# A change to a kernel

A Trainium2 kernel in raw Bass. Each change is traced through the code before it is run; then its result is given, and at the end why.

## The inputs

From the reference program:

~~~python
kernel_name = 'mk_macaron_d1_jaxref_r4_a49bb4'
_drawn_inputs = setup_inputs
def setup_inputs(seed: int=0):
    np.random.seed(seed)
    _w = jnp.asarray
    def _L0_attn_setup():
        import jax, jax.numpy as jnp
        import numpy as np
        B, T, D, H = (4, 512, 256, 16)
        HD = D // H
        EPS = 1e-05
        NEG = 10000000000.0
        key = jax.random.key(seed)
        k1, k2, k3 = jax.random.split(key, 3)
        return {'target': jax.random.normal(k1, (B, T, D), dtype=jnp.float32), 'w_qkv': jax.random.normal(k2, (D, 3 * D), dtype=jnp.float32) * 0.02, 'w_proj': jax.random.normal(k3, (D, D), dtype=jnp.float32) * (0.02 / np.sqrt(24.0)), 'b_proj': jnp.zeros((D,), dtype=jnp.float32), 'ln_gamma': jnp.ones((D,), dtype=jnp.float32), 'ln_beta': jnp.zeros((D,), dtype=jnp.float32)}
    _L0_attn_in = _L0_attn_setup()
    def _L0_ffn_setup():
        import jax, jax.numpy as jnp
        import numpy as np
        B, T, D_IN, D_OUT = (4, 512, 256, 256)
        N_EXPERTS, N_ACTIVE = (8, 2)
        key = jax.random.key(seed)
        k1, k2, k3, k4, k5 = jax.random.split(key, 5)
        s_in = 1.0 / np.sqrt(D_IN)
        x = jax.random.normal(k1, (B, T, D_IN), dtype=jnp.float32)
        w_router = jax.random.uniform(k2, (N_EXPERTS, D_IN), jnp.float32, -s_in, s_in)
        b_router = jax.random.uniform(k3, (N_EXPERTS,), jnp.float32, -s_in, s_in)
        w_experts = jax.random.uniform(k4, (N_EXPERTS, D_OUT, D_IN), jnp.float32, -s_in, s_in)
        b_experts = jax.random.uniform(k5, (N_EXPERTS, D_OUT), jnp.float32, -s_in, s_in)
        return {'x': x, 'w_router': w_router, 'b_router': b_router, 'w_experts': w_experts, 'b_experts': b_experts}
    _L0_ffn_in = _L0_ffn_setup()
    _d = {'L0_attn_target': _L0_attn_in['target'], 'L0_attn_w_qkv': _L0_attn_in['w_qkv'], 'L0_attn_w_proj': _L0_attn_in['w_proj'], 'L0_attn_b_proj': _L0_attn_in['b_proj'], 'L0_attn_ln_gamma': _L0_attn_in['ln_gamma'], 'L0_attn_ln_beta': _L0_attn_in['ln_beta'], 'L0_ffn_w_router': _L0_ffn_in['w_router'], 'L0_ffn_b_router': _L0_ffn_in['b_router'], 'L0_ffn_w_experts': _L0_ffn_in['w_experts'], 'L0_ffn_b_experts': _L0_ffn_in['b_experts']}
    _x0 = _d['L0_attn_target']
    _d['L0_attn_target'] = jax.random.normal(jax.random.fold_in(jax.random.key(seed), 1), (4, 1024, 256), dtype=_x0.dtype)
    del _x0
    return _d
def setup_inputs(seed=0):
    import zlib
    import numpy as np
    out = dict(_drawn_inputs(seed))
    spreads = {'L0_attn_b_proj': (0.0, 0.1),
     'L0_attn_ln_gamma': (1.0, 0.2),
     'L0_attn_ln_beta': (0.0, 0.1)}
    factors = {'L0_attn_w_qkv': 8.0, 'L0_attn_w_proj': 8.0}
    for name, (base, spread) in spreads.items():
        noise = np.random.default_rng([zlib.crc32(name.encode()), seed]).standard_normal(out[name].shape)
        drawn = base * np.exp(spread * noise) if base else spread * noise
        out[name] = jnp.asarray(drawn.astype(out[name].dtype))
    for name, factor in factors.items():
        out[name] = (out[name] * factor).astype(out[name].dtype)
    return out
~~~

## The kernel

This version passes the check below. Parts that the changes do not touch are left out, as marked.

~~~python
from contextlib import ExitStack
import concourse.bass as bass
import numpy as np
from concourse import mybir
F32 = mybir.dt.float32
F32R = mybir.dt.float32r
BF16 = mybir.dt.bfloat16
ALU = mybir.AluOpType
ACT = mybir.ActivationFunctionType
AX = mybir.AxisListType
ds = bass.ds
P = 128
BATCH, SEQ, D = 4, 1024, 256
TOK = BATCH * SEQ
NT = TOK // P
DK = D // P
NE = 8
HEADS, HD = 16, 16
CH = 512
TPC = CH // P
NCH = TOK // CH
EPS = 1e-5
GH = 4
HGS = HEADS // GH
NG = BATCH * HGS
KT = SEQ // P
SLOT = 32
SCALE = HD ** -0.5
MASKED = -1.0e30
ROWS = 6 * HD
MROWS = ROWS + 3
PARTS = ((0, 3), (3, 2), (5, 1))
EPIECES = NE * D // CH
WBANKS = 1 + EPIECES * DK
FIRST = (12, 22, 33, 36)
CREDIT = 8
def at(events):
    return max(events, 0) + CREDIT if isinstance(events, int) else events + CREDIT
class Group:
    def __init__(self, turn, u):
        self.turn, self.u = turn, u
        self.n = 3 * turn + u
    def __add__(self, k):
        return Group(self.turn + (self.u + k) // 3, (self.u + k) % 3)
# ... lines 45 to 48 left out
def build(nc, x, w_qkv, w_proj, b_proj, ln_gamma, ln_beta, w_router, b_router, w_experts, b_experts, out):
# ... lines 50 to 52 left out
    s.q_parts = nc.dram_tensor("q_parts", (3, D, TOK), BF16).ap()
    s.k_parts = nc.dram_tensor("k_parts", (3, D, TOK), BF16).ap()
    s.att_num = nc.dram_tensor("att_num", (D, TOK), F32).ap()
    s.att_rec = nc.dram_tensor("att_rec", (HEADS, TOK), F32).ap()
# ... lines 57 to 63 left out
    with ExitStack() as ctx:
        def sb(name, shape, dt=F32, scope=ctx):
            return scope.enter_context(nc.sbuf_tensor(name, shape, dt))
# ... lines 67 to 76 left out
        s.before = sb("before", [P, TPC * NE, NE])
# ... lines 78 to 83 left out
        s.banks = [ctx.enter_context(nc.psum_tensor(f"bank{n}", [P, CH], F32)) for n in range(8)]
# ... lines 85 to 89 left out
            def _(sp):
                front.sync(sp)
                for one in back.every:
                    sp.sem_inc(one, CREDIT)
                back.sync(sp)
            @block.gpsimd
            def _(pool):
                front.gpsimd(pool)
                back.gpsimd(pool)
            @block.scalar
            def _(act):
                front.scalar(act)
                back.scalar(act)
            @block.tensor
            def _(pe):
                front.tensor(pe)
                back.tensor(pe)
            @block.vector
            def _(dve):
                front.vector(dve)
                back.vector(dve)
def ffn(nc, s, ctx, a, first):
    tag = "a" if first else "c"
    offset = s.behind_v if first else s.v_at
    def sb(name, shape, dt=F32):
        nonlocal offset
        here, size = offset, int(np.prod(shape[1:])) * (2 if dt == BF16 else 4)
        offset += -(-size // 32) * 32
        return nc.alloc_sbuf_tensor_at(f"{tag}_{name}", shape, dt, offset=here)
    every = []
    def sem(name):
        every.append(ctx.enter_context(nc.semaphore(f"{tag}_{name}")))
        return every[-1]
    q = Signals()
    if first:
        def once(name):
            return ctx.enter_context(nc.semaphore(name))
        q.x_in = [once(f"x_in{n}") for n in range(3)]
        q.experts_in = [once(f"experts_in{n}") for n in range(EPIECES)]
        q.router_in, q.bias_in, q.qk_in, q.v_in = once("router_in"), once("bias_in"), once("qk_in"), once("v_in")
        q.later_in = once("later_in")
        q.consts, q.bias_zero, q.bias_step, q.bias_placed = once("consts"), once("bias_zero"), once("bias_step"), once("bias_placed")
        q.w_turned, q.w_hi, q.w_lo, q.wqk_hi, q.wqk_lo = once("w_turned"), once("w_hi"), once("w_lo"), once("wqk_hi"), once("wqk_lo")
    q.normed_stats, q.normed_aggr, q.std_done = sem("normed_stats"), sem("normed_aggr"), sem("std_done")
    q.rstd_done, q.norm_ready, q.xh_ready = sem("rstd_done"), sem("norm_ready"), sem("xh_ready")
# ... lines 135 to 206 left out
    def slots(engine, slot):
        slot(0, 0, 0)
        with engine.Fori(0, pairs) as i:
            for u in range(1, 3):
                slot(2 * i + u, u % 2, i + u // 2)
        for c in range(1 + 2 * pairs, last_slot + 1):
            slot(c, c % 2, c // 2)
    def takes_first(c, n):
        return first and isinstance(c, int) and c == NCH - 1 and n < FIRST[0] // TPC
    def exists(c):
        return not isinstance(c, int) or 0 <= c < NCH
    def tiles(c):
        return ds(TPC * c, TPC)
    def norm_stats(dve, src, m, st_, mv_, n_st, n_ag):
        for t in range(TPC):
            last = dve.bn_stats(st_[:, t, :], src(t))
        last.then_inc(n_st, 1)
        dve.wait_ge(n_st, at(m + 1))
        dve.sem_inc(q.apart, 1)
        for t in range(TPC):
            last = dve.bn_aggr(mv_[:, t, :], st_[:, t, :])
        last.then_inc(n_ag, 1)
    def norm_scale(dve, m, mv_, std_, out_ln, n_sd, n_rc, n_rd):
        dve.wait_ge(n_sd, at(m + 1))
        dve.reciprocal(out_ln[:, :, 0:1], std_[:]).then_inc(n_rc, 1)
        dve.wait_ge(n_rc, at(m + 1))
        dve.scalar_tensor_tensor(out=out_ln[:, :, 1:2], in0=mv_[:, :, 0:1], scalar=-1.0, in1=out_ln[:, :, 0:1],
                                 op0=ALU.mult, op1=ALU.mult).then_inc(n_rd, 1)
    def std_of(act, m, mv_, std_, n_ag, n_sd):
        act.wait_ge(n_ag, at(m + 1))
        act.activation(std_[:], mv_[:, :, 1:2], ACT.Sqrt, bias=s.eps[:, 0:1]).then_inc(n_sd, 1)
    def normalize(act, dst, src, ln_, done):
        for t in range(TPC):
            last = act.activation(dst[:, t, :], src(t), ACT.Identity, scale=ln_(t, 0), bias=ln_(t, 1))
        last.then_inc(done, 1)
    def row(c, t):
        return ds(TPC * c + t, 1)
    def xs_tile(m):
        return lambda t: s.xs[:, row(m, t), :].rearrange("p a d -> p (a d)")
    def ln2_of(m):
        return lambda t, n: s.ln2[:, row(m, t), n:n + 1].rearrange("p a b -> p (a b)")
    def transpose_chunk(dst, src):
        for h in range(DK):
            for t in range(TPC):
                last = nc.tensor.transpose(dst[h][:, t * P:(t + 1) * P], src[:, t, h * P:(h + 1) * P], s.ident[:])
        return last
    def pair_product(out_, w, wcols, xv, xcols, x_moves):
        steps = [(a, b, h) for h in range(DK) for a, b in ((0, 0), (0, 1), (1, 0))]
        for n, (a, b, h) in enumerate(steps):
            wa, xa_ = w[a][:, h, wcols], xv[b][:, h, xcols]
            last = nc.tensor.matmul(out_, wa if x_moves else xa_, xa_ if x_moves else wa,
                                    start=(n == 0), stop=(n == len(steps) - 1))
        return last
    def ring_wait(pe, c, i):
        if i >= 4:
            pe.wait_ge(q.combined, at(32 * c + 2 * (i - 3) if exists(c) else 32 * NCH))
            if not exists(c):
                pe.wait_ge(q.qk_rest, at(4 * (c - 2) + (i - 16) + 1))
        else:
            pe.wait_ge(q.combined, at(32 * (c - 1) + 2 * (13 + i)))
            if first:
                pe.wait_ge(q.qk_rest, at(4 * (c - 2) + i + 1))
    def sync(sp):
        if first:
            def load_x(n, lo, hi):
                sp.dma_start(s.xs[:, lo * TPC:hi * TPC, :], s.x_in[:, lo * TPC:hi * TPC, :]).then_inc(q.x_in[n], 16)
# ... lines 273 to 291 left out
        def load_attention(m, par):
            cols = ds(CH * m, CH)
            sp.wait_ge(q.att_ready, at(m - 1))
            loaded = (q.num_loaded0, q.num_loaded1)[par]
            sp.dma_start(num[par][:], s.att_num[:, cols].rearrange("(k p) n -> p k n", p=P)).then_inc(loaded, 16)
            for h in range(DK):
                rows = s.att_rec[h * KT:(h + 1) * KT, cols].unsqueeze(1).broadcast_to([KT, HD, CH])
                sp.dma_start(rec[par][:, h, :], rows).then_inc(loaded, 16)
        def store_parts(m):
            for j in range(4):
                dst = (s.q_parts, s.k_parts)[j // 2]
                sp.wait_ge(q.qk_lo, at(4 * m + j + 1))
                sp.dma_start(dst[:, (j % 2) * P:(j % 2 + 1) * P, ds(CH * m, CH)].rearrange("a p n -> p a n"),
                             part[j][:]).then_inc(q.stored[j], 16)
        def slot(c, par, nth):
            if first:
                if isinstance(c, int) and c == NCH:
                    sp.wait_ge(q.ffn_bank, at(16 * NCH))
                    a.load(sp, Group(0, 1))
                if isinstance(c, int) and c == NCH - 2:
                    for j in range(4):
                        sp.wait_ge(q.stored[j], at(16 * (SEQ // CH)))
# ... lines 314 to 322 left out
            def lead(early, block):
                if (early, block) == (1, 0):
                    sp.wait_ge(a.v_copied, at(NG))
                    for u in range(3):
                        sp.wait_ge(a.stored[u], at(16 * GH * HGS))
                        sp.wait_ge(a.rec_stored[u], at(16 * GH * HGS))
                    load_attention(0, 0)
                    load_attention(1, 1)
                if (early, block) == (0, -1):
                    load_attention(2, 0)
# ... lines 333 to 338 left out
    def gpsimd(pool):
# ... lines 340 to 350 left out
        def clear_masks():
            for par in range(2):
                pool.memset(mask[par][:], 0.0).then_inc(q.mask_zero, 1)
        def add_tiles(c, which):
            for t in which:
                pool.wait_ge(q.combined, at(8 * (TPC * c + t) + 8))
                pool.sem_inc(q.apart, 1)
                pool.tensor_tensor(s.xs[:, row(c, t), :].rearrange("p a d -> p (a d)"), acc[t % 2][0][:],
                                   acc[t % 2][1][:], ALU.add).then_inc(q.x_ready, 1)
        def low_parts(m):
            for j in range(4):
                pool.wait_ge(q.qk_mid, at(4 * m + j + 1))
                pool.tensor_tensor(part[j][:, 2, :], rest[j % 2][:], part[j][:, 1, :],
                                   ALU.subtract).then_inc(q.qk_lo, 1)
        def add_bias(m):
            pool.wait_ge(q.resid_ready, at(m + 1))
            pool.wait_ge(q.xa_ready, at(2 * m))
            wide = s.bproj[:].unsqueeze(1).broadcast_to([P, TPC, D])
            pool.tensor_tensor(residb[:], resid[:], wide, ALU.add).then_inc(q.resid_bias, 1)
        def shift_x(m):
            pool.wait_ge(q.x2_ready, at(m))
            pool.sem_inc(q.apart, 1)
            pool.tensor_tensor(xb[:], s.xs[:, tiles(m), :], s.beta[:].unsqueeze(1).broadcast_to([P, TPC, D]),
                               ALU.add).then_inc(q.x_shifted, 1)
        def affine_add(m):
            pool.wait_ge(q.y_ready, at(m + 1))
            pool.tensor_tensor(yg[:], yn[:], s.gamma[:].unsqueeze(1).broadcast_to([P, TPC, D]),
                               ALU.mult).then_inc(q.scaled, 1)
            pool.wait_ge(q.scaled, at(m + 1))
            pool.wait_ge(q.x_shifted, at(m + 1))
            pool.sem_inc(q.apart, 1)
            pool.tensor_tensor(s.xs[:, tiles(m), :], yg[:], xb[:], ALU.add).then_inc(q.x2_ready, 1)
        def slot(c, par, nth):
            if first:
                if exists(c):
                    add_tiles(c, range(TPC))
                if exists(c - 1):
                    low_parts(c - 1)
                if isinstance(c, int) and c == NCH - 2:
                    a.ready_group0(pool)
            else:
# ... lines 392 to 401 left out
            def lead(early, block):
                if (early, block) == (0, 2):
                    clear_masks()
                if (early, block) == (1, 4):
                    pool.wait_ge(a.expd, at(a.nexp * (NG - 2)))
                    shift_x(0)
                if (early, block) == (1, 6):
                    add_bias(0)
                if (early, block) == (0, 3):
                    add_bias(1)
                if (early, block) == (0, 4):
                    shift_x(1)
# ... lines 414 to 416 left out
        slots(pool, slot)
        if first:
            pool.wait_ge(q.qk_bank, at(4 * NCH))
    def scalar(act):
        def weights_hi(banks):
            for k in banks:
                act.wait_ge(q.w_turned, k + 1)
                if k == 0:
                    src, dst = ring[0][:, 0:DK * NE], s.wr[0][:].rearrange("p k e -> p (k e)")
                else:
                    n, half = divmod(k - 1, DK)
                    src, dst = ring[k % 4][:], s.we[0][:, half, n * CH:(n + 1) * CH]
                act.activation(dst, src, ACT.Copy).then_inc(q.w_hi, 1)
        def split_hi(m, par):
            act.wait_ge(q.turned, at(m + 1))
            act.wait_ge(q.ffn_bank, at(16 * (m - 1)))
            for h in range(DK):
                act.activation(xt[par][0][:, h, :], pt[h][:], ACT.Copy).then_inc(q.hi_ready, 1)
        def logits_out(m):
            act.wait_ge(q.router_done, at(m + 1))
            act.wait_ge(q.logits_turned, at(m))
            act.activation(logits_t[:], pr[0:NE, :], ACT.Identity, bias=s.brouter[:, 0:1]).then_inc(q.logits_ready, 1)
        def mask_out(m, par):
            act.wait_ge(q.mask_turned, at(m + 1))
            act.wait_ge(q.bias_done, at(2 * (m - 1)))
            act.activation(mask_t[par][:], pr_b[:], ACT.Copy).then_inc(q.maskt_ready, 1)
        def bias_out(c, pair):
            act.wait_ge(q.bias_done, at(2 * c + pair + 1))
            act.wait_ge(q.combined, at(8 * (TPC * (c - 1) + 2 * pair + 2)))
            act.activation(ybias[pair][:].rearrange("p t d -> p (t d)"), pb[:], ACT.Copy).then_inc(q.bias_ready, 1)
        def spread(m):
            std_of(act, m, mv, std, q.normed_aggr, q.std_done)
        def norm(m):
            act.wait_ge(q.norm_ready, at(m + 1))
            act.wait_ge(q.turned, at(m))
            act.sem_inc(q.apart, 1)
            normalize(act, xh, xs_tile(m), lambda t, n: ln[:, t, n:n + 1], q.xh_ready)
        def norm2(m):
            std_of(act, m, mv2, std2, q.aggr2, q.std2)
            act.wait_ge(q.norm2, at(m + 1))
            act.wait_ge(q.turned2, at(m))
            act.sem_inc(q.apart, 1)
            normalize(act, xh2, xs_tile(m), ln2_of(m), q.xh2_ready)
        def split2(m):
            act.wait_ge(q.turned2, at(m + 1))
            act.wait_ge(q.v_bank, at(2 * m))
            act.wait_ge(q.qk_bank, at(4 * m))
            act.wait_ge(q.lo2_ready, at(m))
            for h in range(DK):
                act.activation(xt2[:, h, :], pt[h][:], ACT.Copy)
                last = act.activation(xt2r[0][:, h, :], pt[h][:], ACT.Copy)
            last.then_inc(q.hi2_ready, 1)
        def v_out(m):
            for pair in range(2):
                act.wait_ge(q.v_bank, at(2 * m + pair + 1))
                act.sem_inc(q.apart, 1)
                act.activation(s.v_all[:, ds(TPC * m + 2 * pair, 2), :], pt[pair][:].rearrange("p (t d) -> p t d", d=D),
                               ACT.Copy).then_inc(q.v_ready, 1)
        def qk_hi(m, j):
            act.wait_ge(q.qk_bank, at(4 * m + j + 1))
            act.wait_ge(q.stored[j], at(16 * m))
            act.activation(part[j][:, 0, :], ring[j][:], ACT.Copy).then_inc(q.qk_hi, 1)
        def qk_mid(m, j):
            act.wait_ge(q.qk_rest, at(4 * m + j + 1))
            act.activation(part[j][:, 1, :], rest[j % 2][:], ACT.Copy).then_inc(q.qk_mid, 1)
        def residual(m):
            act.wait_ge(q.resid_bias, at(m))
            act.sem_inc(q.apart, 1)
            normalize(act, resid, xs_tile(m), ln2_of(m), q.resid_ready)
        def norm3(m):
            std_of(act, m, mv3, std3, q.aggr3, q.std3)
            act.wait_ge(q.norm3, at(m + 1))
            act.wait_ge(q.scaled, at(m))
            normalize(act, yn, lambda t: xa[:, t, :], lambda t, n: ln3[:, t, n:n + 1], q.y_ready)
        def slot(c, par, nth):
            if exists(c):
                bias_out(c, 0)
            if first and exists(c - 1):
                norm2(c - 1)
            if not first and exists(c + 2):
                norm3(c + 2)
            if exists(c + 1):
                split_hi(c + 1, 1 - par)
                logits_out(c + 1)
            if exists(c):
                bias_out(c, 1)
            if first and exists(c - 1):
                split2(c - 1)
                v_out(c - 1)
            if not first and exists(c + 3):
                residual(c + 3)
            if exists(c + 2):
                spread(c + 2)
            if exists(c + 1):
                mask_out(c + 1, 1 - par)
            if exists(c + 2):
                norm(c + 2)
            if first and exists(c - 1):
                for j in (0, 2):
                    qk_hi(c - 1, j)
                    qk_hi(c - 1, j + 1)
                    qk_mid(c - 1, j)
                    qk_mid(c - 1, j + 1)
        if first:
            act.dma_start(wr_in[:], s.w_router).then_inc(q.router_in, 16)
            act.dma_start(be_in[:], s.b_experts).then_inc(q.bias_in, 16)
            act.dma_start(s.brouter[:], s.b_router).then_inc(q.router_in, 16)
            act.dma_start(wqk_in, s.w_qk).then_inc(q.qk_in, 16)
            act.dma_start(s.wv[:], s.w_v).then_inc(q.v_in, 16)
            act.wait_ge(q.consts, 3)
            act.activation(unused[:], s.eps[:, 0:1], ACT.Sqrt)
            weights_hi((0,))
            spread(0)
            norm(0)
            weights_hi(range(1, 5))
            split_hi(0, 0)
            weights_hi(range(5, WBANKS))
            act.wait_ge(q.router_in, 2 * 16)
            act.sem_inc(q.apart, 1)
            logits_out(0)
            act.wait_ge(q.qk_in, 16)
            act.activation(s.wqk[0][:], wqk_in, ACT.Copy).then_inc(q.wqk_hi, 1)
            mask_out(0, 0)
            spread(1)
            norm(1)
        else:
            def lead(early, block):
                if (early, block) == (1, 5):
                    act.wait_ge(a.v_copied, at(NG))
                    residual(0)
                if (early, block) == (0, 2):
                    residual(1)
                if (early, block) == (0, 1):
                    std_of(act, 0, mv3, std3, q.aggr3, q.std3)
                if (early, block) == (0, 5):
                    std_of(act, 0, mv, std, q.normed_aggr, q.std_done)
                    std_of(act, 1, mv3, std3, q.aggr3, q.std3)
                if (early, block) == (0, 7):
                    split_hi(0, 0)
                if (early, block) == (0, 8):
                    logits_out(0)
            a.scalar(act, lead)
            mask_out(0, 0)
            spread(1)
            norm(1)
        slots(act, slot)
        if first:
            for j in range(4):
                act.wait_ge(q.stored[j], at(16 * NCH))
    def tensor(pe):
        def turn(m):
            pe.wait_ge(q.xh_ready, at(m + 1))
            if first:
                pe.wait_ge(q.v_ready, at(2 * (m - 2)))
            elif isinstance(m, int):
                pe.wait_ge(q.xa_ready, at(2 * min(m + 2, NCH)))
            else:
                pe.wait_ge(q.xa_ready, at(2 * (m + 2)))
            pe.wait_ge(q.lo_ready, at(2 * m))
            transpose_chunk(pt, xh).then_inc(q.turned, 1)
        def router(m, par):
            pe.wait_ge(q.lo_ready, at(2 * m + 2))
            pe.wait_ge(q.maskt_ready, at(m))
            pair_product(pr[0:NE, :], s.wr, slice(0, NE), xt[par], slice(0, CH), True).then_inc(q.router_done, 1)
        def turn_logits(m):
            pe.wait_ge(q.logits_ready, at(m + 1))
            pe.sem_inc(q.apart, 1)
            for t in range(TPC):
                last = nc.tensor.transpose(pr[:, t * NE:(t + 1) * NE], logits_t[:, t * P:(t + 1) * P],
                                           s.ident[0:NE, 0:NE])
            last.then_inc(q.logits_turned, 1)
        def turn_mask(m, par):
            pe.wait_ge(q.mask_ready, at(m + 1))
            nc.tensor.transpose(pr_b[:], mask[par][:].rearrange("p t e -> p (t e)"),
                                s.ident_b[:]).then_inc(q.mask_turned, 1)
        def bias(c, par, pair):
            pe.wait_ge(q.maskt_ready, at(c + 1))
            pe.wait_ge(q.bias_ready, at(2 * c + pair))
            for i in range(2):
                last = nc.tensor.matmul(pb[:, i * D:(i + 1) * D], mask_t[par][:], s.bias_rows[:, 2 * pair + i, :],
                                        start=True, stop=True)
            last.then_inc(q.bias_done, 1)
        def experts(c, par, t, which=range(4)):
            for n in which:
                ring_wait(pe, c, 4 * t + n)
                pair_product(ring[n][:], s.we, slice(n * CH, (n + 1) * CH), xt[par], slice(t * P, (t + 1) * P),
                             False).then_inc(q.ffn_bank, 1)
                if (t, n) == (TPC - 1, 2) and exists(c + 1):
                    turn_mask(c + 1, 1 - par)
                if takes_first(c, n):
                    if (t, n) == (0, 0):
                        pe.wait_ge(a.consts, at(2))
                        pe.wait_ge(q.maskt_ready, at(NCH))
                    a.first_scores(pe, FIRST[0] // TPC * t + n, FIRST[0] // TPC * t + n + 1)
        def turn2(m):
            pe.wait_ge(q.xh2_ready, at(m + 1))
            pe.wait_ge(q.lo_ready, at(2 * min(m + 3, NCH) if isinstance(m, int) else 2 * (m + 3)))
            pe.wait_ge(q.v_ready, at(2 * m))
            transpose_chunk(pt, xh2).then_inc(q.turned2, 1)
        def values(m):
            pe.wait_ge(q.hi2_ready, at(m + 1))
            for pair in range(2):
                for i in range(2):
                    for h in range(DK):
                        t = 2 * pair + i
                        last = nc.tensor.matmul(pt[pair][:, i * D:(i + 1) * D], xt2[:, h, t * P:(t + 1) * P],
                                                s.wv[:, h, :], start=(h == 0), stop=(h == DK - 1))
                last.then_inc(q.v_bank, 1)
        def queries_keys(m, c):
            pe.wait_ge(q.lo2_ready, at(m + 1))
            for j in range(4):
                ring_wait(pe, c, 16 + j)
                pair_product(ring[j][:], s.wqk, slice(j * P, (j + 1) * P), xt2r, slice(0, CH),
                             True).then_inc(q.qk_bank, 1)
        def project(m, par, pairs=(0, 1)):
            pe.wait_ge(q.att_ready, at(m + 1))
            pe.wait_ge(q.lo_ready, at(2 * (m - 1) if not isinstance(m, int) or m > 1 else 0))
            pe.wait_ge(q.xa_ready, at(2 * m))
            for pair in pairs:
                for i in range(2):
                    for h in range(DK):
                        t = 2 * pair + i
                        last = nc.tensor.matmul(pt[pair][:, i * D:(i + 1) * D], att[par][:, h, t * P:(t + 1) * P],
                                                s.wp[:, h, :], start=(h == 0), stop=(h == DK - 1))
                last.then_inc(q.proj_bank, 1)
        def slot(c, par, nth):
            if not first and exists(c + 2):
                project(c + 2, par)
            if first and isinstance(c, int) and c == 0:
                experts(0, 0, 0, (0, 1))
                turn_mask(0, 0)
                experts(0, 0, 0, (2,))
                pe.wait_ge(q.bias_placed, 16 * 3 * TPC)
                bias(0, 0, 0)
                experts(0, 0, 0, (3,))
            elif exists(c):
                bias(c, par, 0)
                experts(c, par, 0)
            if exists(c + 1):
                turn(c + 1)
            if exists(c):
                experts(c, par, 1)
            if exists(c + 1):
                router(c + 1, 1 - par)
            if first and not exists(c):
                pe.wait_ge(q.bias_ready, at(2 * NCH))
                pe.wait_ge(q.qk_rest, at(4 * (NCH - 1)))
                a.first_scores(pe, FIRST[0], FIRST[1])
            if first and exists(c - 1):
                turn2(c - 1)
            if first and not exists(c):
                a.first_scores(pe, FIRST[1], FIRST[2])
            if exists(c):
                bias(c, par, 1)
                experts(c, par, 2)
            if exists(c + 1):
                turn_logits(c + 1)
            if first and exists(c - 1):
                values(c - 1)
            if first and not exists(c):
                a.first_scores(pe, FIRST[2], FIRST[3])
                pe.wait_ge(a.mread, at(FIRST[3]))
            if exists(c):
                experts(c, par, 3)
            if first and exists(c - 1):
                queries_keys(c - 1, c)
        def turn_weights(banks):
            for k in banks:
                if k >= 4:
                    pe.wait_ge(q.w_lo, k - 3)
                if k == 0:
                    pe.wait_ge(q.router_in, 2 * 16)
                    for h in range(DK):
                        last = nc.tensor.transpose(ring[0][:, h * NE:(h + 1) * NE], wr_in[:, h * P:(h + 1) * P],
                                                   s.ident[0:NE, 0:NE])
                else:
                    n, half = divmod(k - 1, DK)
                    pe.wait_ge(q.experts_in[n], 16)
                    for i in range(4):
                        last = nc.tensor.transpose(ring[k % 4][:, i * P:(i + 1) * P],
                                                   we_in[:, 4 * n + i, half * P:(half + 1) * P], s.ident[:])
                last.then_inc(q.w_turned, 1)
        if first:
            pe.wait_ge(q.consts, 4)
            turn_weights(range(5))
            turn(0)
            turn_weights(range(5, WBANKS))
            pe.wait_ge(q.w_lo, 1)
            router(0, 0)
            turn_logits(0)
            pe.wait_ge(q.w_lo, WBANKS)
            pe.wait_ge(q.v_in, 16)
            pe.wait_ge(q.wqk_lo, 1)
        else:
            def lead(early, block):
                if (early, block) == (1, 10):
                    pe.wait_ge(a.mread, at(a.max_banks))
                    project(0, 0, (0,))
                if (early, block) == (1, 11):
                    project(0, 0, (1,))
                if (early, block) == (0, 2):
                    project(1, 1, (0,))
                if (early, block) == (0, 3):
                    project(1, 1, (1,))
                if (early, block) == (0, 6):
                    turn(0)
                if (early, block) == (0, 8):
                    router(0, 0)
                if (early, block) == (0, 9):
                    turn_logits(0)
            a.tensor(pe, lead)
            turn_mask(0, 0)
            pe.wait_ge(a.expd, at(a.nexp * NG))
            pe.wait_ge(a.o_copied, at(2 * NG))
        slots(pe, slot)
        if first:
            pe.wait_ge(q.v_ready, at(2 * NCH))
            pe.wait_ge(q.qk_rest, at(4 * NCH))
    def vector(dve):
        def weights_lo(banks):
            for k in banks:
                dve.wait_ge(q.w_hi, k + 1)
                if k == 0:
                    src = ring[0][:, 0:DK * NE]
                    hi, lo = (w[:].rearrange("p k e -> p (k e)") for w in s.wr)
                else:
                    n, half = divmod(k - 1, DK)
                    src = ring[k % 4][:]
                    hi, lo = (w[:, half, n * CH:(n + 1) * CH] for w in s.we)
                dve.tensor_tensor(lo, src, hi.bitcast(F32), ALU.subtract).then_inc(q.w_lo, 1)
        def bias_parts():
            dve.wait_ge(q.bias_in, 16)
            dve.tensor_copy(be_part[:, 0, :], be_in[:]).then_inc(q.bias_step, 1)
            dve.wait_ge(q.bias_step, 1)
            dve.tensor_tensor(be_rest[:], be_in[:], be_part[:, 0, :], ALU.subtract).then_inc(q.bias_step, 1)
            dve.wait_ge(q.bias_step, 2)
            dve.tensor_copy(be_part[:, 1, :], be_rest[:]).then_inc(q.bias_step, 1)
            dve.wait_ge(q.bias_step, 3)
            dve.tensor_tensor(be_part[:, 2, :], be_rest[:], be_part[:, 1, :], ALU.subtract).then_inc(q.bias_step, 1)
        def norm(m):
            if first and isinstance(m, int) and m <= 2:
                dve.wait_ge(q.x_in[m], 16)
                dve.sem_inc(q.apart, 1)
            if not first:
                dve.wait_ge(q.x2_ready, at(m + 1))
                dve.sem_inc(q.apart, 1)
            norm_stats(dve, xs_tile(m), m, st, mv, q.normed_stats, q.normed_aggr)
        def scale(m):
            norm_scale(dve, m, mv, std, ln, q.std_done, q.rstd_done, q.norm_ready)
        def norm2(m):
            dve.wait_ge(q.x_ready, at(TPC * m + TPC))
            dve.sem_inc(q.apart, 1)
            norm_stats(dve, xs_tile(m), m, st2, mv2, q.st2, q.aggr2)
            norm_scale(dve, m, mv2, std2, s.ln2[:, tiles(m), :], q.std2, q.rstd2, q.norm2)
        def split_lo(m, par):
            for h in range(DK):
                dve.wait_ge(q.hi_ready, at(2 * m + h + 1))
                dve.tensor_tensor(xt[par][1][:, h, :], pt[h][:], xt[par][0][:, h, :].bitcast(F32),
                                  ALU.subtract).then_inc(q.lo_ready, 1)
        def split2(m):
            dve.wait_ge(q.hi2_ready, at(m + 1))
            dve.wait_ge(q.qk_bank, at(4 * m))
            dve.tensor_tensor(xt2r[1][:], xt2[:], xt2r[0][:].bitcast(F32), ALU.subtract).then_inc(q.lo2_ready, 1)
        def ranks(m, par):
            dve.wait_ge(q.logits_turned, at(m + 1))
            dve.tensor_copy(logits[:], pr[:, 0:TPC * NE]).then_inc(q.logits_copied, 1)
            dve.wait_ge(q.logits_copied, at(m + 1))
            other = logits[:].rearrange("p (t e) -> p t e", e=NE).unsqueeze(2).broadcast_to([P, TPC, NE, NE])
            own = logits[:].unsqueeze(2).broadcast_to([P, TPC * NE, NE])
            wide = lambda a: a[:].rearrange("p (t e) f -> p t e f", e=NE)
            own4 = own.rearrange("p (t e) f -> p t e f", e=NE)
            dve.tensor_tensor(wide(eq), other, own4, ALU.is_equal).then_inc(q.rank_step, 1)
            dve.tensor_tensor(wide(gt), other, own4, ALU.is_gt).then_inc(q.rank_step, 1)
            dve.wait_ge(q.rank_step, at(5 * m + 1))
            dve.tensor_tensor(wins[:], eq[:], s.before[:], ALU.mult).then_inc(q.rank_step, 1)
            dve.wait_ge(q.rank_step, at(5 * m + 3))
            dve.tensor_tensor(eq[:], wins[:], gt[:], ALU.add).then_inc(q.rank_step, 1)
            dve.wait_ge(q.rank_step, at(5 * m + 4))
            dve.tensor_reduce(rank[:], eq[:], AX.X, ALU.add).then_inc(q.rank_step, 1)
            dve.wait_ge(q.rank_step, at(5 * m + 5))
            dve.wait_ge(q.mask_zero, at(2))
            dve.wait_ge(q.mask_turned, at(m - 1))
            copies = rank[:].rearrange("p (t e) -> p t e", e=NE).unsqueeze(2).broadcast_to([P, TPC, 3, NE])
            dve.tensor_scalar(mask[par][:, :, 0:3 * NE].rearrange("p t (a e) -> p t a e", e=NE), copies,
                              2.0, 0.5, ALU.is_lt, ALU.mult).then_inc(q.mask_ready, 1)
        def combine(c, par, t):
            done = 8 * (TPC * c + t)
            for n in range(4):
                dve.wait_ge(q.ffn_bank, at(16 * c + 4 * t + n + 1))
                if n == 0:
                    dve.wait_ge(q.bias_ready, at(2 * c + t // 2 + 1))
                    dve.wait_ge(q.mask_ready, at(c + 1))
                    dve.wait_ge(q.x_ready, at(TPC * c + t - 1))
                for i in range(2):
                    dst = acc[t % 2][i]
                    if n:
                        dve.wait_ge(q.combined, at(done + 2 * (n - 1) + i + 1))
                        base = dst[:]
                    else:
                        base = (ybias[t // 2][:, t % 2, :], xs_tile(c)(t))[i]
                    dve.scalar_tensor_tensor(out=dst[:], in0=ring[n][:, i * D:(i + 1) * D],
                                             scalar=mask[par][:, t, 2 * n + i:2 * n + i + 1], in1=base,
                                             op0=ALU.mult, op1=ALU.add).then_inc(q.combined, 1)
                if takes_first(c, n):
                    a.first_reads(dve, FIRST[0] // TPC * t + n, FIRST[0] // TPC * t + n + 1)
        def qk_rests(m):
            for j in range(4):
                dve.wait_ge(q.qk_hi, at(4 * m + j + 1))
                dve.wait_ge(q.qk_lo, at(4 * m + j - 1))
                dve.tensor_tensor(rest[j % 2][:], ring[j][:], part[j][:, 0, :], ALU.subtract).then_inc(q.qk_rest, 1)
        def attended(m, par, nth):
            dve.wait_ge((q.num_loaded0, q.num_loaded1)[par], at(16 * 3 * (nth + 1)))
            dve.wait_ge(q.proj_bank, at(2 * (m - 1)))
            dve.tensor_tensor(att[par][:], num[par][:], rec[par][:], ALU.mult).then_inc(q.att_ready, 1)
        def add_residual(m):
            dve.wait_ge(q.resid_bias, at(m + 1))
            dve.wait_ge(q.y_ready, at(m))
            for pair in range(2):
                dve.wait_ge(q.proj_bank, at(2 * m + pair + 1))
                dve.tensor_tensor(xa[:, 2 * pair:2 * pair + 2, :], pt[pair][:].rearrange("p (t d) -> p t d", d=D),
                                  residb[:, 2 * pair:2 * pair + 2, :], ALU.add).then_inc(q.xa_ready, 1)
            dve.wait_ge(q.xa_ready, at(2 * m + 2))
            norm_stats(dve, lambda t: xa[:, t, :], m, st3, mv3, q.st3, q.aggr3)
        def scale3(m):
            norm_scale(dve, m, mv3, std3, ln3, q.std3, q.rstd3, q.norm3)
        def slot(c, par, nth):
            if first and exists(c - 1):
                norm2(c - 1)
            if first and not exists(c):
                a.first_reads(dve, FIRST[0], FIRST[1])
            if not first and exists(c + 2):
                add_residual(c + 2)
                scale3(c + 2)
            if exists(c):
                combine(c, par, 0)
            if exists(c + 1):
                split_lo(c + 1, 1 - par)
            if exists(c):
                combine(c, par, 1)
            if not first and exists(c + 3):
                attended(c + 3, 1 - par, nth + 1 + par)
            if exists(c):
                combine(c, par, 2)
            if exists(c + 1):
                ranks(c + 1, 1 - par)
            if first and exists(c - 1):
                split2(c - 1)
            if first and not exists(c):
                a.first_reads(dve, FIRST[1], FIRST[3])
            if exists(c + 2):
                norm(c + 2)
                scale(c + 2)
            if exists(c):
                combine(c, par, 3)
            if first and exists(c - 1):
                qk_rests(c - 1)
        if first:
            norm(0)
            bias_parts()
            scale(0)
            dve.wait_ge(q.consts, 5)
            dve.sem_inc(q.apart, 1)
            dve.tensor_copy(s.ident_b[:], s.ident[:]).then_inc(q.consts, 1)
            weights_lo(range(5))
            split_lo(0, 0)
            weights_lo(range(5, WBANKS))
            ranks(0, 0)
            dve.wait_ge(q.wqk_hi, 1)
            dve.tensor_tensor(s.wqk[1][:], wqk_in, s.wqk[0][:].bitcast(F32), ALU.subtract).then_inc(q.wqk_lo, 1)
            norm(1)
            scale(1)
        else:
            def scale_tiles(dst, src, ln_, done):
                for t in range(TPC):
                    last = dve.tensor_scalar(dst[:, t, :], src(t), ln_[:, t, 0:1], ln_[:, t, 1:2], ALU.mult, ALU.add)
                last.then_inc(done, 1)
            def sublayer(m):
                dve.wait_ge(q.norm3, at(m + 1))
                dve.wait_ge(q.x2_ready, at(m))
                dve.sem_inc(q.apart, 1)
                scale_tiles(yn, lambda t: xa[:, t, :], ln3, q.y_ready)
                dve.wait_ge(q.y_ready, at(m + 1))
                dve.tensor_tensor(yg[:], yn[:], s.gamma[:].unsqueeze(1).broadcast_to([P, TPC, D]),
                                  ALU.mult).then_inc(q.scaled, 1)
                dve.wait_ge(q.scaled, at(m + 1))
                dve.wait_ge(q.x_shifted, at(m + 1))
                dve.sem_inc(q.apart, 1)
                dve.tensor_tensor(s.xs[:, tiles(m), :], yg[:], xb[:], ALU.add).then_inc(q.x2_ready, 1)
            def lead(early, block):
                if (early, block) == (1, 24):
                    dve.wait_ge(a.v_copied, at(NG))
                    attended(0, 0, 0)
                    attended(1, 1, 0)
                if (early, block) == (0, 0):
                    add_residual(0)
                    scale3(0)
                    sublayer(0)
                    norm(0)
                    add_residual(1)
                    scale(0)
                    dve.wait_ge(q.norm_ready, at(1))
                    scale_tiles(xh, xs_tile(0), ln, q.xh_ready)
                    scale3(1)
                    sublayer(1)
                    split_lo(0, 0)
                    attended(2, 0, 1)
                    dve.wait_ge(q.resid_bias, at(2))
                    dve.sem_inc(q.apart, 1)
                    scale_tiles(resid, xs_tile(2), s.ln2[:, tiles(2), :], q.resid_ready)
                if (early, block) == (0, 2):
                    ranks(0, 0)
                    norm(1)
                    scale(1)
# ... lines 930 to 935 left out
def query_blocks():
    for i in range(KT):
        for lo in range(0, (i + 1) * P, CH):
            width = min(CH, (i + 1) * P - lo)
            yield i, lo, width, CH // width, lo + width == (i + 1) * P
def key_blocks():
    for half in range(SEQ // CH):
        for j in range((half + 1) * CH // P):
            start = max(0, j * P - half * CH)
            yield j, half, start, CH - start
def max_units():
    return [(i, lo, width, range(c, c + hp), diagonal) for i, lo, width, hp, diagonal in query_blocks()
            for c in range(0, GH, hp)]
def exp_units():
    return [[range(c, c + CH // width) for c in range(0, GH, CH // width)] for _, _, _, width in key_blocks()]
def attention(nc, s, ctx):
# ... lines 952 to 961 left out
    def sb(name, shape, dt=F32):
        nonlocal offset
        here, size = offset, int(np.prod(shape[1:])) * (2 if dt == BF16 else 4)
        offset += -(-size // 32) * 32
        return nc.alloc_sbuf_tensor_at(f"b_{name}", shape, dt, offset=here)
    a = Signals()
    a.every = every = []
    def sem(name):
        every.append(ctx.enter_context(nc.semaphore(f"b_{name}")))
        return every[-1]
# ... lines 972 to 1003 left out
    def slots(engine, slot):
        slot(Group(0, 0))
        with engine.Fori(0, (NG - 4) // 3) as i:
            for u in range(1, 4):
                slot(Group(i, 0) + u)
        for g in range(NG - 3, NG):
            slot(Group(0, 0) + g)
    def exists(g):
        return not isinstance(g.n, int) or 0 <= g.n < NG
    def lead_step(lead, g, block):
        if isinstance(g.n, int) and g.n >= NG - 2:
            lead(NG - 1 - g.n, block)
    def stream(g):
        rest = [(g + 1, n) for n in range(early, len(munits))] if exists(g + 1) else []
        new = [(g + 2, n) for n in range(early)] if exists(g + 2) else []
        turn = [(g + 1, None)] if exists(g + 1) else []
        return rest + new[:3] + turn + new[3:]
    first_stream = ([(Group(0, 0), n) for n in range(len(munits))] + [(Group(0, 1), n) for n in range(3)] + [(Group(0, 0), None)]
                    + [(Group(0, 1), n) for n in range(3, early)])
    def place(g, n):
        return nmax + early + nmax * g.n + n, (early + n) % 3
    def exp_bank(g, unit):
        return (nexp * g.u + unit) % 3
    unit0 = [sum(len(u) for u in eunits[:b]) for b in range(nkb + 1)]
    sel_blocks = [b for b, (j, half, start, width) in enumerate(keys) if half * CH + start == j * P]
    def load(sp, g):
        sp.wait_ge(escore, at(nexp * (g.n - 2)))
        head, tok = (g.n % HGS) * (GH * HD), (g.n // HGS) * SEQ
        for part, (piece, reps) in enumerate(PARTS):
            rows = slice(piece * HD, (piece + reps) * HD)
            q_src = s.q_parts[part, ds(head, GH * HD), ds(tok, SEQ)].rearrange("(c r) n -> r c n", r=HD)
            for a in range(reps):
                sp.dma_start(qs[g.u][(piece + a) * HD:(piece + a + 1) * HD, :, :], q_src).then_inc(loaded[g.u], 16)
                k_src = s.k_parts[a, ds(head, GH * HD), ds(tok, SEQ)].rearrange("(c r) n -> r c n", r=HD)
                sp.dma_start(ks[g.u][(piece + a) * HD:(piece + a + 1) * HD, :, :], k_src).then_inc(loaded[g.u], 16)
    def copy_values(pool, g):
        src = s.v_all[:, ds((g.n // HGS) * KT, KT), ds((g.n % HGS) * (GH * HD), GH * HD)]
        pool.tensor_copy(vs[g.u][:, :, :, 0:HD], src.rearrange("p j (c r) -> p j c r", r=HD)).then_inc(v_copied, 1)
    def ones(pool, u):
        pool.memset(vs[u][:, :, :, HD:SLOT], 1.0).then_inc(vones, 1)
        pool.wait_ge(vones, at(2 * u + 1))
        pool.memset(ks[u][ROWS:MROWS, :, :], 1.0).then_inc(vones, 1)
        pool.wait_ge(vones, at(2 * u + 2))
    def ready_group0(pool):
        pool.memset(masked_b[:], 0.0).then_inc(consts, 1)
        pool.wait_ge(consts, at(1))
        pool.affine_select(out=masked_b[:], in_=masked_b[:], compare_op=ALU.is_ge, fill=MASKED, base=0,
                           pattern=[[-1, P]], channel_multiplier=1).then_inc(consts, 1)
        pool.wait_ge(consts, at(2))
        ones(pool, 0)
        copy_values(pool, Group(0, 0))
# ... lines 1055 to 1072 left out
    def max_read(dve, entry, position, bank):
        g, n = entry
        dve.wait_ge(mscore, at(position + 1))
        if n is None:
            t, r, m = turned, turned_rest, mparts[g.u]
            dve.tensor_copy(t[:], ms[bank][0:GH * KT, 0:P]).then_inc(mread, 1)
            dve.wait_ge(mread, at(position + 1))
            if not (isinstance(g.turn, int) and g.turn == 0):
                dve.wait_ge(mplaced[g.u], at(16 * 3 * g.turn))
            dve.tensor_copy(m[:, 0, :], t[:]).then_inc(mpart, 1)
# ... lines 1083 to 1098 left out
    def first_bank(position):
        return 0 if position < FIRST[0] else position % 3
    def first_scores(pe, lo, hi):
        for position in range(lo, hi):
            if position < FIRST[0]:
                pe.wait_ge(mread, at(position))
            max_scores(pe, first_stream[position], position, first_bank(position))
    def first_reads(dve, lo, hi):
        for position in range(lo, hi):
            max_read(dve, first_stream[position], position, first_bank(position))
    def sync(sp, lead):
        def place_maxima(g):
            sp.wait_ge(mpart, at(5 * g.n + 5))
            for part in range(3):
                sp.dma_start(qs[g.u][ROWS + part:ROWS + part + 1, :, :].rearrange("a c n -> a (c n)"),
                             mparts[g.u][:, part, :]).then_inc(mplaced[g.u], 16)
        def store(g):
            head, tok = (g.n % HGS) * (GH * HD), (g.n // HGS) * SEQ
            sp.wait_ge(o_copied, at(2 * g.n + 2))
            for c in range(GH):
                sp.dma_start(s.att_num[ds(head + c * HD, HD), ds(tok, SEQ)],
                             oev[g.u][SLOT * c:SLOT * c + HD, :]).then_inc(stored[g.u], 16)
                sp.dma_start(den[g.u][SLOT * c:SLOT * (c + 1), :],
                             oev[g.u][SLOT * c + HD:SLOT * c + HD + 1, :]).then_inc(den_placed[g.u], 16)
        def store_inverse(g):
            tok = (g.n // HGS) * SEQ
            sp.wait_ge(inverted, at(g.n + 1))
            for c in range(GH):
                dst = s.att_rec[ds((g.n % HGS) * GH + c, 1), ds(tok, SEQ)].rearrange("a (p n) -> (a p) n", p=SLOT)
                sp.dma_start(dst, rcp[g.u][SLOT * c:SLOT * (c + 1), :]).then_inc(rec_stored[g.u], 16)
# ... lines 1129 to 1131 left out
        def slot(g):
            if exists(g + 2):
                load(sp, g + 2)
            lead_step(lead, g, -1)
            if exists(g + (-1)):
                store(g + (-1))
            lead_step(lead, g, 0)
            if exists(g + (-1)):
                store_inverse(g + (-1))
            if exists(g + 1):
                place_maxima(g + 1)
# ... lines 1143 to 1151 left out
        def slot(g):
            for b, (j, half, start, width) in enumerate(keys):
                if b in sel_blocks:
                    pool.wait_ge(expd, at(nexp * g.n + unit0[b + 1]))
                    pool.sem_inc(apart, 1)
                    part = probs[b % 3][:, :, 0:P]
                    pool.affine_select(out=part, in_=part, compare_op=ALU.is_ge, fill=0.0, base=0,
                                       pattern=[[0, GH], [1, P]], channel_multiplier=-1).then_inc(kept, 1)
                if b == 4 and exists(g + 1):
                    pool.wait_ge(summed, at(nkb * (g.n - 1)))
                    copy_values(pool, g + 1)
                lead_step(lead, g, b)
        slots(pool, slot)
    def scalar(act, lead):
        def copy_out(g, half):
            act.wait_ge(summed, at(nkb * g.n + (4 if half == 0 else nkb)))
            if isinstance(g.turn, int) and g.turn == 0:
                pass
            else:
                act.wait_ge(stored[g.u], at(16 * GH * g.turn))
                act.wait_ge(den_placed[g.u], at(16 * GH * g.turn))
            act.activation(oev[g.u][:, half * CH:(half + 1) * CH], os_[half][:], ACT.Copy).then_inc(o_copied, 1)
# ... lines 1174 to 1192 left out
        def exp_unit(g, b, n):
            j, half, start, width = keys[b]
            unit = unit0[b] + n
            if unit == 0:
                pe.wait_ge(mplaced[g.u], at(16 * 3 * (g.turn + 1)))
            pe.wait_ge(expd, at(nexp * g.n + unit - 2))
            for a, c in enumerate(eunits[b][n]):
                first_q = half * CH + start
                last = nc.tensor.matmul(es[exp_bank(g, unit)][:, a * width:(a + 1) * width],
                                        ks[g.u][:, c, j * P:(j + 1) * P], qs[g.u][:, c, first_q:first_q + width],
                                        start=True, stop=True)
            last.then_inc(escore, 1)
# ... lines 1205 to 1245 left out
        def invert(g):
            dve.wait_ge(den_placed[g.u], at(16 * GH * (g.turn + 1)))
            dve.wait_ge(rec_stored[g.u], at(16 * GH * g.turn))
            dve.reciprocal(rcp[g.u][:], den[g.u][:]).then_inc(inverted, 1)
        def slot(g):
            for at, entry in enumerate(stream(g)):
                max_read(dve, entry, *place(g, at))
                if at == 16 and exists(g + (-1)):
                    invert(g + (-1))
                lead_step(lead, g, at)
            if not stream(g):
                lead_step(lead, g, 0)
            if not stream(g) and exists(g + (-1)):
                invert(g + (-1))
# ... lines 1260 to 1268 left out
INPUTS = ("L0_attn_target", "L0_attn_w_qkv", "L0_attn_w_proj", "L0_attn_b_proj", "L0_attn_ln_gamma", "L0_attn_ln_beta",
          "L0_ffn_w_router", "L0_ffn_b_router", "L0_ffn_w_experts", "L0_ffn_b_experts")
def kernel(**inputs):
# ... lines 1272 to 1276 left out
    for name in INPUTS:
        a = np.ascontiguousarray(inputs[name])
        arrays[name] = a
        args.append(nc.dram_tensor(name, a.shape, mybir.dt.from_np(a.dtype), kind="ExternalInput").ap())
    out = nc.dram_tensor("out", (BATCH, SEQ, D), F32, kind="ExternalOutput").ap()
# ... lines 1282 to 1285 left out
~~~

## The check

Each version is built for the chip and then run in the instruction-level simulator with its race detector on. The run must end, and the outputs must be finite and agree with the reference within bounds. A version can fail by a data race, a semaphore race, a deadlock, NaN or inf, wrong values, a read of memory that it has not written, or a refusal by the build. The simulator fills memory that was never written with NaN and refuses most reads of bytes that still belong to an earlier tile. The race detector takes semaphore waits and drains, with what follows from them, as order. Queue order serves between TensorE's matmuls and transposes, except in the row-tile case below; on another engine it does not order a compute instruction's write after an earlier compute instruction's read, whatever the distance. It also counts as data races, when nothing orders them, two engines on one PSUM bank and 32-partition quadrant, reads included; two matmuls from different row tiles of one tiling mode into one bank and quadrant; and two Pool instructions in which different Q7 cores both read or both write the same 16 partitions, the cores being counted from each operand's start partition. A wait on an engine's compute instruction covers its earlier compute instructions. Most reads of SBUF or PSUM bytes last written under another tensor's name are refused, padding included.

## Change 1, to the kernel above

~~~diff
--- before.py
+++ after.py
@@ -614,6 +614,9 @@
             pe.wait_ge(q.v_ready, at(2 * m))
             transpose_chunk(pt, xh2).then_inc(q.turned2, 1)
         def values(m):
+            if isinstance(m, int) and m == 0:
+                pe.wait_ge(q.v_in, 16)
+                pe.wait_ge(q.wqk_lo, 1)
             pe.wait_ge(q.hi2_ready, at(m + 1))
             for pair in range(2):
                 for i in range(2):
@@ -705,8 +708,6 @@
             router(0, 0)
             turn_logits(0)
             pe.wait_ge(q.w_lo, WBANKS)
-            pe.wait_ge(q.v_in, 16)
-            pe.wait_ge(q.wqk_lo, 1)
         else:
             def lead(early, block):
                 if (early, block) == (1, 10):
~~~

### Trace

1. Inventory.
   - Hunk 1 adds `pe.wait_ge(q.v_in, 16)` and `pe.wait_ge(q.wqk_lo, 1)` to `values(m)`, under `if isinstance(m, int) and m == 0`.
   - Hunk 2 removes the same two waits from the TensorE lead-in, after `pe.wait_ge(q.w_lo, WBANKS)`.
   - Semaphores touched: `v_in`, `wqk_lo`. Buffers guarded: `s.wv`, `s.wqk`. No shape, bank or operand changes.

2. What the removed waits covered.
   - `act.dma_start(s.wv[:], s.w_v).then_inc(q.v_in, 16)` fills `s.wv`. It is first read as the moving operand in `values`: `s.wv[:, h, :]`.
   - `wqk_lo` is raised by DVE's `tensor_tensor(s.wqk[1][:], wqk_in, ...)`. The reader is `pair_product(ring[j][:], s.wqk, ...)` in `queries_keys`.

3. When does `values` get an integer 0?
   - Its call is `if first and exists(c - 1): values(c - 1)`, so m = 0 means c = 1.
   - `slots` emits `slot(0, 0, 0)` with a Python c of 0. Then c - 1 = -1, `exists(-1)` is False, and `values` is not called.
   - Next is `with engine.Fori(0, pairs) as i`, with `slot(2 * i + u, u % 2, i + u // 2)` for u = 1, 2. The first trip, i = 0 and u = 1, is the machine's c = 1.
   - At build time c is the expression 2*i + 1, and m = c - 1 is 2*i.

4. Could that m count as an int?
   - `i` is a runtime loop register. The kernel itself separates such values from constants: `exists` returns True for `not isinstance(c, int)`, and `turn2` chooses `2 * min(m + 3, NCH) if isinstance(m, int) else 2 * (m + 3)`. In the body, `isinstance(m, int)` is therefore False.
   - One body also serves every trip, so a wait for trip 0 alone could not appear there as a constant case.

5. Do the unrolled slots supply m = 0?
   - They run over `range(1 + 2 * pairs, last_slot + 1)`. The definition of `pairs` is left out, but with any trip in the loop they begin at c = 3 or later, so m is at least 2. With NCH = 8, three trips would give c = 1..6 in the loop and 7, 8 after it.
   - The condition is false at each of these. The added lines therefore emit nothing, and the change amounts to deleting both waits.

6. Is `wqk_lo` covered another way?
   - `queries_keys` waits `q.lo2_ready` for at(m + 1), which DVE's `split2` raises. In DVE's program `split2` comes after the `s.wqk[1]` subtraction, and a wait on an engine's compute instruction covers its earlier compute instructions.
   - That subtraction itself waited `q.wqk_hi`, so ScalarE's write of `s.wqk[0]` is ordered too. Closed by the `lo2_ready` wait.

7. Is `v_in` covered another way?
   - Before its first matmul, `values(0)` waits `q.hi2_ready`, raised by ScalarE's `split2`. ScalarE issued the `s.wv` DMA earlier, but issue is not completion: the Trainium skill's DMA page says order comes from the completion semaphore, with the full increment meaning the data has landed.
   - ScalarE's printed waits in the lead-in are `q.consts`, `q.w_turned`, `q.router_in`, `q.qk_in` and the chunk signals; none is `v_in`.
   - Does `qk_in`, raised by the DMA issued just before, help? It is a different semaphore on an earlier DMA. The same page says completion is not FIFO per issuing engine, so nothing about `s.wv` follows.
   - The other printed TensorE waits (`experts_in`, `router_in`, `w_lo`, `v_ready` among them) trace to other DMAs or to compute. DVE's printed lead-in waits `x_in`, `bias_in`, `consts`, `wqk_hi`; no line there waits `v_in`.
   - Parts of sync and gpsimd are left out; no printed line of either waits `v_in`.

8. Consequence at the first loop trip: four tiles times two halves of matmul read `s.wv` while the DMA write of the same bytes has no ordering edge to them. By timing the DMA very likely landed long before, since all of chunk 0's experts run first. Values would then be right and the bytes written, but the detector counts waits rather than elapsed time.

9. Other outcomes: removing waits adds no cycle, so no new hang follows. No increment is added, moved or cleared, and no operand changes for the build to refuse.

10. Weighing: the guard is a build-time test that the loop's symbolic index never satisfies. `wqk` stays ordered through `lo2_ready`, while `s.wv` loses its only printed wait. The forecast is a data race between the `s.wv` DMA write and the first `values` matmuls, on every schedule as far as the printed waits show.

Verdict before the run: it fails with a data race (chance of passing: 4 in 100).

### Result

The version failed with a data race.

~~~text
RaceCondition: Single-core race (core 0)
READ(a_wv_88) without proper synchronization with prior op WRITE(a_wv_88) that updates v_in to 16, but this READ only waited on v_in >= 0. The prior op is SDMA packets on HWDGE queue of Activation (qActDynamicHW) engines 0,1,2,3,4,5,6,7,8,9,10,11,12,13,14,15 (#4 on engine 0).
Prior Instruction I-1980 : ACT DMACopy out=[dt.float32@a_wv_88_set:[[512, 128], [256, 2], [1, 256]]] in=[dt.float32@L0_attn_w_qkv_set+512:[[768, 128], [98304, 2], [1, 256]]] queue=qActDynamicHW mode=Copy oob_is_err=True cce_op=AluOpType.bypass single_packet=False ant_dge_precooked=True  update:S[v_in]+=16
Current Instruction I-4694 :  PE Matmult wait:S[a_hi2_ready]>=R[PE_tmp_4626] out=[dt.float32@bank0_set:[[512, 128], [1, 256]]] in=[dt.float32@a_wv_88_set:[[512, 128], [1, 256]], dt.float32@a_xt2_114_set:[[1024, 128], [1, 128]]] start_tensor_calc=True stop_tensor_calc=False tile_size=(128, 128) tile_position=(0, 0) 
~~~

## Trying a fix

Steps 3 to 5, 7 and 8 hold: I-4694 is the `values` matmul reading `a_wv_88`, which I-1980 writes, with `v_in` waited only to 0 instead of 16. The guard is never true; both waits must be emitted unconditionally in `values`, before its first matmul.

~~~diff
--- before.py
+++ after.py
@@ -615,7 +615,6 @@
             transpose_chunk(pt, xh2).then_inc(q.turned2, 1)
         def values(m):
-            if isinstance(m, int) and m == 0:
-                pe.wait_ge(q.v_in, 16)
-                pe.wait_ge(q.wqk_lo, 1)
+            pe.wait_ge(q.v_in, 16)
+            pe.wait_ge(q.wqk_lo, 1)
             pe.wait_ge(q.hi2_ready, at(m + 1))
             for pair in range(2):
~~~

Every copy of `values`, the looped ones included, now waits for the full 16 of `v_in` before reading `s.wv`. Neither printed producer repeats, so constant thresholds stay met on later trips, and both producers run in lead-ins independent of `values`, so no cycle forms. The remaining risk is a left-out buffer overlap that leaned on the early waits; ScalarE's `norm(1)` waits `norm_ready`, which already covers DVE's read of `wqk_in`. A pass is expected. Chance of passing: 94 in 100.

The patched version passed the check.

The pass confirms that an emitted `v_in` wait supplies the missing order; the patched version was not run on a chip. It cures the fault and keeps the move out of the lead-in, though both looped copies repeat the two waits on each trip. The try's "both waits must be emitted unconditionally in `values`" is too strong: the Python-int `c == 0` branch of TensorE's `slot` would also serve, and step 6 finds `wqk_lo` covered by `lo2_ready`.

## Why change 1 failed

The rule comes from the Trainium skill's DMA page: only the full completion increment says that the data has landed. Before the change, the lead-in waits, emitted once before the loop, protected `s.wv` for every later trip. A chip has no such order either once they are gone, so stale weights are possible there; whether the late read would really meet them is not run.

The trace in hindsight. The forecast was right, by the right cause. Steps 3 to 5 fix why the waits vanish, and step 7 decides the case by separating DMA issue from completion. The message settles step 7's doubt about left-out lines: no hidden wait covered `s.wv`. Step 5's "three trips" is an illustration resting on the left-out `pairs`; the finding does not need it. Step 6's closing through `lo2_ready` agrees with the printed order in `vector`, but no run tested it: the failing run stopped at `s.wv`, and the patched version emits the `wqk_lo` wait as well. Step 8's belief that the DMA landed long before is not run.

To carry over. When a one-time DMA wait moves under an `isinstance(m, int)` guard, find which call would carry that integer: if the first use falls in the register-driven loop body, the guard emits no wait before that use. Then check whether another wait for that DMA's full count is ordered before the use, on the same engine or on one whose later signal it waits for.
